# First version of a fused four-layer graph network (three GAT layers, one polynomial-attention layer, residual LayerNorms) in raw Bass with hand-written semaphores

A Trainium2 kernel in raw Bass, reviewed for correctness before it was run.

## The reference

~~~python
import numpy as np
import jax
import jax.numpy as jnp
def _softmax(x, axis=-1):
    return jax.nn.softmax(x, axis=axis)
def _gelu(x):
    return jax.nn.gelu(x, approximate=True)
def _silu(x):
    return jax.nn.silu(x)
def _sigmoid(x):
    return jax.nn.sigmoid(x)
def _layernorm(x, axis=-1, eps=1e-05):
    m = jnp.mean(x, axis=axis, keepdims=True)
    v = jnp.var(x, axis=axis, keepdims=True)
    return (x - m) / jnp.sqrt(v + eps)
def _scatter_add(tgt, idx, src, axis=0):
    return tgt.at[idx].add(src)
def _segment_sum(src, seg, n):
    return jax.ops.segment_sum(src, seg, n)
kernel_name = 'mk_adj_resnorm_d4_adj_r2_c90026'
def setup_inputs(seed: int=0):
    np.random.seed(seed)
    _w = jnp.asarray
    def _rec_inputs():
        import jax
        import jax.numpy as jnp
        _gk = jax.random.key(seed)
        x = -9.806e-05 + 1 * jax.random.normal(jax.random.fold_in(_gk, 1), (2048, 64), jnp.float32)
        _a = jax.random.bernoulli(jax.random.fold_in(_gk, 2), 0.00390625, (2048, 2048))
        _a = jnp.logical_or(_a, jnp.swapaxes(_a, -1, -2))
        _a = jnp.logical_or(_a, jnp.eye(2048, dtype=bool))
        adj = _a.astype(jnp.int32)
        return (x, adj)
    x, adj = _rec_inputs()
    def _L0_gnn_setup():
        import jax, jax.numpy as jnp
        import numpy as np
        ALPHA = 0.2
        NEG_BIG = jnp.float32(-9000000000000000.0)
        key = jax.random.key(seed)
        k1, k2, k3, k4 = jax.random.split(key, 4)
        N, F_IN, F_OUT = (4096, 64, 64)
        inputs = jax.random.normal(k1, (N, F_IN), dtype=jnp.float32)
        adj = jax.random.randint(k2, (N, N), 0, 2, dtype=jnp.int32)
        gain = 1.414
        lim_w = gain * np.sqrt(6.0 / (F_IN + F_OUT))
        W = jax.random.uniform(k3, (F_IN, F_OUT), dtype=jnp.float32, minval=-lim_w, maxval=lim_w)
        lim_a = gain * np.sqrt(6.0 / (2 * F_OUT + 1))
        a = jax.random.uniform(k4, (2 * F_OUT, 1), dtype=jnp.float32, minval=-lim_a, maxval=lim_a)
        return {'inputs': inputs, 'adj': adj, 'W': W, 'a': a}
    _L0_gnn_all = _L0_gnn_setup()
    _L0_gnn_in = {k: v for k, v in _L0_gnn_all.items() if k in ('W', 'a')}
    del _L0_gnn_all
    def _L1_gnn_setup():
        import jax, jax.numpy as jnp
        import numpy as np
        N = 2048
        OUT = 64
        EMB = 8
        K_TAYLOR = 4
        EPS = 1e-12
        key = jax.random.key(seed)
        k1, k2, k3, k4 = jax.random.split(key, 4)
        h = jax.random.normal(k1, (N, OUT), dtype=jnp.float32)
        adj = jax.random.randint(k2, (N, N), 0, 2, dtype=jnp.int32)
        w_k = jax.random.normal(k3, (OUT, EMB), dtype=jnp.float32)
        w_q = jax.random.normal(k4, (OUT, EMB), dtype=jnp.float32)
        return {'h': h, 'adj': adj, 'w_k': w_k, 'w_q': w_q}
    _L1_gnn_all = _L1_gnn_setup()
    _L1_gnn_in = {k: v for k, v in _L1_gnn_all.items() if k in ('w_k', 'w_q')}
    del _L1_gnn_all
    def _L2_gnn_setup():
        import jax, jax.numpy as jnp
        import numpy as np
        ALPHA = 0.2
        NEG_INF = -9000000000000000.0
        key = jax.random.key(seed)
        k1, k2, k3, k4 = jax.random.split(key, 4)
        N, F_IN, F_OUT = (512, 64, 64)
        h = jax.random.normal(k1, (N, F_IN), dtype=jnp.float32)
        adj = jax.random.randint(k2, (N, N), 0, 2, dtype=jnp.int32)
        lim_W = 1.414 * np.sqrt(6.0 / (F_IN + F_OUT))
        W = jax.random.uniform(k3, (F_IN, F_OUT), minval=-lim_W, maxval=lim_W, dtype=jnp.float32)
        lim_a = 1.414 * np.sqrt(6.0 / (2 * F_OUT + 1))
        a = jax.random.uniform(k4, (2 * F_OUT, 1), minval=-lim_a, maxval=lim_a, dtype=jnp.float32)
        return {'h': h, 'adj': adj, 'W': W, 'a': a}
    _L2_gnn_all = _L2_gnn_setup()
    _L2_gnn_in = {k: v for k, v in _L2_gnn_all.items() if k in ('W', 'a')}
    del _L2_gnn_all
    def _L3_gnn_setup():
        import jax, jax.numpy as jnp
        import numpy as np
        N = 4096
        F_IN = 64
        F_OUT = 64
        NEG_SLOPE = 0.01
        MASK_FILL = -1000000000000.0
        key = jax.random.key(seed)
        k1, k2, k3, k4 = jax.random.split(key, 4)
        x = jax.random.normal(k1, (N, F_IN), dtype=jnp.float32)
        adj_matrix = jax.random.randint(k2, (N, N), 0, 2, dtype=jnp.int32)
        W = jax.random.normal(k3, (F_IN, F_OUT), dtype=jnp.float32) * (1.0 / np.sqrt(F_IN))
        a = jax.random.normal(k4, (2 * F_IN, 1), dtype=jnp.float32) * (1.0 / np.sqrt(2 * F_IN))
        return {'x': x, 'adj_matrix': adj_matrix, 'W': W, 'a': a}
    _L3_gnn_all = _L3_gnn_setup()
    _L3_gnn_in = {k: v for k, v in _L3_gnn_all.items() if k in ('W', 'a')}
    del _L3_gnn_all
    return {'x': x, 'adj': adj, 'L0_gnn_W': _L0_gnn_in['W'], 'L0_gnn_a': _L0_gnn_in['a'], 'L1_gnn_w_k': _L1_gnn_in['w_k'], 'L1_gnn_w_q': _L1_gnn_in['w_q'], 'L2_gnn_W': _L2_gnn_in['W'], 'L2_gnn_a': _L2_gnn_in['a'], 'L3_gnn_W': _L3_gnn_in['W'], 'L3_gnn_a': _L3_gnn_in['a']}
def reference(x, adj, L0_gnn_W, L0_gnn_a, L1_gnn_w_k, L1_gnn_w_q, L2_gnn_W, L2_gnn_a, L3_gnn_W, L3_gnn_a):
    import jax
    import jax.numpy as jnp
    def _L0_gnn_ref(inputs, adj, W, a):
        import jax, jax.numpy as jnp
        import numpy as np
        ALPHA = 0.2
        NEG_BIG = jnp.float32(-9000000000000000.0)
        Wh = inputs @ W
        F_out = W.shape[1]
        a_src = a[:F_out, 0]
        a_dst = a[F_out:, 0]
        e = (Wh @ a_src)[:, None] + (Wh @ a_dst)[None, :]
        e = jnp.where(e > 0, e, ALPHA * e)
        scores = jnp.where(adj > 0, e, NEG_BIG)
        attention = jax.nn.softmax(scores, axis=1)
        h_prime = attention @ Wh
        return jax.nn.elu(h_prime)
    def _L1_gnn_ref(h, adj, w_k, w_q):
        import jax, jax.numpy as jnp
        import numpy as np
        N = 2048
        OUT = 64
        EMB = 8
        K_TAYLOR = 4
        EPS = 1e-12
        h = h - h.mean(axis=-1, keepdims=True)
        h = h / jnp.maximum(jnp.linalg.norm(h, axis=-1, keepdims=True), EPS)
        k = h @ w_k
        q = h @ w_q
        scores = k @ q.T / jnp.sqrt(jnp.float32(EMB))
        a_att = jax.nn.softmax(scores, axis=-1)
        a = adj.astype(jnp.float32) * a_att
        a = a / a.sum(axis=-1, keepdims=True)
        result = a
        fact = 1.0
        for i in range(2, K_TAYLOR):
            a = a @ a
            fact = fact * i
            result = result + a / fact
        return result @ h
    def _L2_gnn_ref(h, adj, W, a):
        import jax, jax.numpy as jnp
        import numpy as np
        ALPHA = 0.2
        NEG_INF = -9000000000000000.0
        F_OUT = W.shape[1]
        Wh = h @ W
        a1, a2 = (a[:F_OUT, 0], a[F_OUT:, 0])
        e = (Wh @ a1)[:, None] + (Wh @ a2)[None, :]
        e = jax.nn.leaky_relu(e, negative_slope=ALPHA)
        scores = jnp.where(adj > 0, e, jnp.float32(NEG_INF))
        attention = jax.nn.softmax(scores, axis=1)
        h_prime = attention @ Wh
        return jax.nn.elu(h_prime)
    def _L3_gnn_ref(x, adj_matrix, W, a):
        import jax, jax.numpy as jnp
        import numpy as np
        N = 4096
        F_IN = 64
        F_OUT = 64
        NEG_SLOPE = 0.01
        MASK_FILL = -1000000000000.0
        h = x @ W
        a1 = a[:F_OUT, 0]
        a2 = a[F_OUT:, 0]
        f1 = h @ a1
        f2 = h @ a2
        e = jax.nn.leaky_relu(f1[:, None] + f2[None, :], NEG_SLOPE)
        e = jnp.where(adj_matrix > 0, e, MASK_FILL)
        attention = jax.nn.softmax(e, axis=1)
        h_prime = attention @ h
        return jax.nn.elu(h_prime)
    x = _layernorm(x + _L0_gnn_ref(x, adj, L0_gnn_W, L0_gnn_a), axis=-1)
    x = _layernorm(x + _L1_gnn_ref(x, adj, L1_gnn_w_k, L1_gnn_w_q), axis=-1)
    x = _layernorm(x + _L2_gnn_ref(x, adj, L2_gnn_W, L2_gnn_a), axis=-1)
    x = _layernorm(x + _L3_gnn_ref(x, adj, L3_gnn_W, L3_gnn_a), axis=-1)
    return x
_drawn_inputs = setup_inputs
def setup_inputs(seed=0):
    import zlib
    import numpy as np
    out = dict(_drawn_inputs(seed))
    spreads = {}
    factors = {}
    for name, (base, spread) in spreads.items():
        noise = np.random.default_rng([zlib.crc32(name.encode()), seed]).standard_normal(out[name].shape)
        drawn = base * np.exp(spread * noise) if base else spread * noise
        out[name] = jnp.asarray(drawn.astype(out[name].dtype))
    for name, factor in factors.items():
        out[name] = (out[name] * factor).astype(out[name].dtype)
    return out
~~~

## The kernel

A first version; none has passed the check yet.

The kernel runs all four layers on chip, keeping the adjacency as uint8 and one 2048×2048 fp32 probability matrix in SBUF. The GAT scores are factored as `max(r_i, b_j) * adj` with the remaining exponential folded into the values, so each block costs one DVE instruction and the row sum comes from an extra value column. The attention layer rebuilds fp32-accurate scores from three-way bf16 splits, and applies A, A² and A⁴ to the normalised features by repeated products. ELU, LayerNorm and the next layer's inputs are interleaved with the following group's blocks, ordered by counting semaphores.

~~~python
from contextlib import ExitStack
import concourse.bass as bass
from concourse import mybir
ALU = mybir.AluOpType
ACT = mybir.ActivationFunctionType
F32 = mybir.dt.float32
BF16 = mybir.dt.bfloat16
U8 = mybir.dt.uint8
AX_X = mybir.AxisListType.X
def graph_layers(nc, x_in, adj_in, weights_in, out, slopes):
    PART = 128
    F = 64
    N = x_in.shape[1] // F * PART
    NT = N // PART
    GT = 4
    NG = NT // GT
    GW = GT * PART
    FV = F + 1
    E = 8
    NL = 3
    LW = 2 * F + 2
    STACK = 9 * E
    STACKM = STACK + 3
    SCORE_SCALE = 1.0 / float(E) ** 0.5
    LN_EPS = 1e-5
    NORM_SCALE = 2.0 ** 40
    LN_BOUND = 2.0801
    HALF_LN_SCALE = 0.5 * 40 * 0.6931471805599453
    with ExitStack() as ctx:
        def sb(name, shape, dt):
            return ctx.enter_context(nc.sbuf_tensor(name, shape, dt))
        def sem(name):
            return ctx.enter_context(nc.semaphore(name))
        adj = sb("adj", [PART, NG, NT, GW], U8)
        prob = sb("prob", [PART, NG, NT, GW], F32)
        x = sb("x", [PART, NT, F], F32)
        y = sb("y", [PART, NT, F], F32)
        val = sb("val", [PART, 2, NT, FV], F32)
        wts = sb("wts", [F, NL * LW + 2 * E], F32)
        a_rep = [prob[0:F, 0, al, 0:PART + 2] for al in range(NL)]
        w_src = sb("w_src", [F, NL, PART], F32)
        w_ext = sb("w_ext", [F, NL, F + 2], F32)
        w_dst2 = sb("w_dst2", [F, NL], F32)
        ident = sb("ident", [PART, PART], F32)
        identb = sb("identb", [PART, PART], BF16)
        ones = sb("ones", [F, PART], F32)
        cst = sb("cst", [PART, 4], F32)
        xT = sb("xT", [F, NG, GW], F32)
        r_row = sb("r_row", [PART, NG, GW], F32)
        stackT = r_row[:, :, :].rearrange("p g i -> p (g i)").bitcast(BF16).rearrange("p (w g i) -> p w g i", w=2, g=NG)
        kT, qT = stackT[0:STACKM, 0], stackT[0:STACKM, 1]
        d_col = sb("d_col", [PART, NT], F32)
        b_col = sb("b_col", [PART, 2, NT], F32)
        dmax = sb("dmax", [PART, 1], F32)
        dmax1 = sb("dmax1", [1, 1], F32)
        shift = sb("shift", [PART, NL, 4], F32)
        ln_norm = sb("ln_norm", [PART, NL], F32)
        rinv = sb("rinv", [PART, NT], F32)
        h = sb("h", [PART, 2, GT, F], F32)
        e = sb("e", [PART, 2, GT, F], F32)
        stats = sb("stats", [PART, 2, GT, 6], F32)
        mv = sb("mv", [PART, 2, GT, 2], F32)
        v, lnv, r0, sq, vsq, corr, rstd = (sb(n, [PART, 2, GT], F32) for n in
                                           ("v", "lnv", "r0", "sq", "vsq", "corr", "rstd"))
        kq = sb("kq", [PART, 3, GT, 2 * E], F32)
        kq_part = sb("kq_part", [PART, 3, GT, 2 * E], BF16)
        k_stack = sb("k_stack", [PART, NT, STACKM], BF16)
        q_stack = y[:, :, :].bitcast(BF16)[:, :, 0:STACKM]
        mx = sb("mx", [PART, 3, NT], F32)
        psum = ctx.enter_context(nc.psum_tensor("psum", [PART, 8, 512], F32))
        TR, SRC, WH, MISC = 4, 5, 6, 7
        def acc(b):
            return psum[:, b, 0:GT * FV].rearrange("p (t f) -> p t f", f=FV)
        def wh(b):
            return psum[:, b, 0:GT * (F + 2)].rearrange("p (t f) -> p t f", f=F + 2)
        def tiles(g):
            return slice(g * GT, (g + 1) * GT)
        SLOT = [0, 1, 0]
        x_loaded = sem("x_loaded")
        w_loaded = sem("w_loaded")
        adj_loaded = [sem(f"adj_loaded{n}") for n in range(NG * 4)]
        stored = sem("stored")
        zeroed = sem("zeroed")
        ident_ready = sem("ident_ready")
        consts_ready = sem("consts_ready")
        arep_ready = sem("arep_ready")
        wa_done = sem("wa_done")
        wcopy_ready = sem("wcopy_ready")
        wsq_ready = sem("wsq_ready")
        wnorm_done = sem("wnorm_done")
        lnnorm_ready = sem("lnnorm_ready")
        bound_ready = sem("bound_ready")
        dmax_part = sem("dmax_part")
        dmax_turned = sem("dmax_turned")
        dmax_one = sem("dmax_one")
        dmax_spread = sem("dmax_spread")
        dmax_ready = sem("dmax_ready")
        shift_ready = sem("shift_ready")
        tr_done = sem("tr_done")
        xT_ready = sem("xT_ready")
        wh_done = sem("wh_done")
        src_done = sem("src_done")
        d_ready = sem("d_ready")
        relu_ready = sem("relu_ready")
        r_ready = sem("r_ready")
        b_ready = sem("b_ready")
        weight_ready = sem("weight_ready")
        val_ready = sem("val_ready")
        p_ready = sem("p_ready")
        acc_done = sem("acc_done")
        rinv_ready = sem("rinv_ready")
        h_ready = sem("h_ready")
        neg_ready = sem("neg_ready")
        e_ready = sem("e_ready")
        y0_ready = sem("y0_ready")
        y_ready = sem("y_ready")
        stats_ready = sem("stats_ready")
        mv_ready = sem("mv_ready")
        v_ready = sem("v_ready")
        lnv_ready = sem("lnv_ready")
        r0_ready = sem("r0_ready")
        newton = sem("newton")
        x_ready = sem("x_ready")
        hn_ready = sem("hn_ready")
        kq_done = sem("kq_done")
        kq_step = sem("kq_step")
        stacks_ready = sem("stacks_ready")
        stackT_done = sem("stackT_done")
        stackT_ready = sem("stackT_ready")
        max_scores = sem("max_scores")
        mx_ready = sem("mx_ready")
        m_step = sem("m_step")
        mT_done = sem("mT_done")
        mT_ready = sem("mT_ready")
        scores_done = sem("scores_done")
        exp_done = sem("exp_done")
        pa_ready = sem("pa_ready")
        va_done = sem("va_done")
        va_rinv = sem("va_rinv")
        va_ready = sem("va_ready")
        res_ready = sem("res_ready")
        def norm_at(layer, g):
            if layer == 0:
                return 2 * g
            if layer == "h":
                return 2 * g + 1
            return 2 * NG + (layer - 1) * NG + g
        def turn_at(al, g):
            return {0: 0, "h": 1, 1: 2, 2: 3}[al] * NG + g
        LAYER = [0, 2, 3]
        TERM = [1.0, 0.5, 0.0, 1.0 / 6.0]
        block = ctx.enter_context(nc.Block())
        @block.sync
        def _(sp):
            sp.dma_start(x[:, :, :], x_in.rearrange("p (t f) -> p t f", f=F)).then_inc(x_loaded, 16)
            sp.dma_start(wts[:, :], weights_in).then_inc(w_loaded, 16)
            for g in range(NG):
                sp.wait_ge(x_ready, 3 * NG + g + 1)
                sp.dma_start(out[:, g * GT * F:(g + 1) * GT * F],
                             x[:, tiles(g), :].rearrange("p t f -> p (t f)")).then_inc(stored, 16)
            sp.wait_ge(stored, 16 * NG)
        def norm_pool(pool, i, is_h):
            b = i % 2
            pool.wait_ge(mv_ready, i + 1)
            if is_h:
                pool.tensor_scalar(v[:, b, :], mv[:, b, :, 1], float(F), 1e-24, ALU.mult, ALU.max).then_inc(v_ready, 1)
            else:
                pool.tensor_scalar(v[:, b, :], mv[:, b, :, 1], LN_EPS, None, ALU.add).then_inc(v_ready, 1)
            pool.wait_ge(r0_ready, i + 1)
            pool.tensor_tensor(sq[:, b, :], r0[:, b, :], r0[:, b, :], ALU.mult).then_inc(newton, 1)
            pool.wait_ge(newton, 4 * i + 1)
            pool.tensor_tensor(vsq[:, b, :], sq[:, b, :], v[:, b, :], ALU.mult).then_inc(newton, 1)
            pool.wait_ge(newton, 4 * i + 2)
            pool.tensor_scalar(corr[:, b, :], vsq[:, b, :], -0.5, 1.5, ALU.mult, ALU.add).then_inc(newton, 1)
            pool.wait_ge(newton, 4 * i + 3)
            pool.tensor_tensor(rstd[:, b, :], corr[:, b, :], r0[:, b, :], ALU.mult).then_inc(newton, 1)
        @block.gpsimd
        def _(pool):
            pool.memset(ident[:, :], 0.0).then_inc(zeroed, 1)
            for g in range(NG):
                for c in range(4):
                    pool.dma_start(adj[:, g, 4 * c:4 * c + 4, :],
                                   adj_in[g, :, 4 * c * GW:(4 * c + 4) * GW].rearrange("p (t i) -> p t i", i=GW),
                                   max_dma_last_dim=8192).then_inc(adj_loaded[4 * g + c], 16)
                    if g == 0 and c == 0:
                        pool.wait_ge(zeroed, 1)
                        pool.affine_select(out=ident[:, :], in_=ident[:, :], compare_op=ALU.not_equal, fill=1.0,
                                           base=0, pattern=[[-1, PART]], channel_multiplier=1).then_inc(ident_ready, 1)
            for g in range(NG):
                norm_pool(pool, norm_at(0, g), False)
                norm_pool(pool, norm_at("h", g), True)
            for layer in range(1, 4):
                for g in range(NG):
                    norm_pool(pool, norm_at(layer, g), False)
        def turned_act(act, n, g):
            act.wait_ge(tr_done, n + 1)
            act.activation(xT[:, g, :], psum[0:F, TR, :], ACT.Copy).then_inc(xT_ready, 1)
        def weights_act(act, al, g):
            k = al * NG + g
            act.wait_ge(shift_ready, 3 * (al + 1))
            act.wait_ge(d_ready, k + 1)
            act.activation(b_col[:, al % 2, tiles(g)], d_col[:, tiles(g)], ACT.Exp, bias=shift[:, al, 2:3],
                           scale=1.0 - slopes[al]).then_inc(b_ready, 1)
            act.activation(val[:, SLOT[al], tiles(g), F], d_col[:, tiles(g)], ACT.Exp, bias=shift[:, al, 3:4],
                           scale=slopes[al]).then_inc(weight_ready, 1)
        def row_act(act, al, g):
            k = al * NG + g
            act.wait_ge(src_done, k + 1)
            act.activation(r_row[:, g, :], psum[:, SRC, :], ACT.Relu, bias=shift[:, al, 1:2],
                           scale=1.0 - slopes[al]).then_inc(relu_ready, 1)
            act.wait_ge(relu_ready, k + 1)
            act.activation(r_row[:, g, :], r_row[:, g, :], ACT.Exp, scale=-1.0).then_inc(r_ready, 1)
        def elu_act(act, al, g):
            k = al * NG + g
            act.wait_ge(h_ready, k + 1)
            act.activation(e[:, k % 2], h[:, k % 2], ACT.Relu, scale=-1.0).then_inc(neg_ready, 1)
            act.wait_ge(neg_ready, k + 1)
            act.activation(e[:, k % 2], e[:, k % 2], ACT.Exp, scale=-1.0).then_inc(e_ready, 1)
        def norm_act(act, i, is_h):
            b = i % 2
            act.wait_ge(v_ready, i + 1)
            act.activation(lnv[:, b, :], v[:, b, :], ACT.Ln, scale=NORM_SCALE if is_h else 1.0).then_inc(lnv_ready, 1)
            act.wait_ge(lnv_ready, i + 1)
            act.activation(r0[:, b, :], lnv[:, b, :], ACT.Exp, scale=-0.5,
                           bias=cst[:, 1:2] if is_h else cst[:, 0:1]).then_inc(r0_ready, 1)
        def next_inputs_act(act, al, g):
            turned_act(act, turn_at(al, g), g)
            weights_act(act, al, g)
            row_act(act, al, g)
        def layer1_act(act):
            for g in range(NG):
                for which, dst in ((0, kT), (1, qT)):
                    act.wait_ge(stackT_done, 2 * g + which + 1)
                    act.activation(dst[0:STACKM, g, :], turned_stack(which), ACT.Copy).then_inc(stackT_ready, 1)
            for g in range(NG):
                act.wait_ge(mT_done, g + 1)
                act.activation(kT[0:STACKM, g, :], turned_stack(g % 2), ACT.Copy).then_inc(mT_ready, 1)
            for n in range(NG * NT // 2):
                act.wait_ge(scores_done, n + 1)
                pair = psum[:, 2 + 2 * (n % 3):4 + 2 * (n % 3), :]
                act.activation(pair, pair, ACT.Exp, scale=SCORE_SCALE).then_inc(exp_done, 1)
            for g in range(NG):
                norm_act(act, norm_at(1, g), False)
                next_inputs_act(act, 1, g)
        def turned_stack(which):
            return psum[0:STACKM, [SRC, MISC][which], :].bitcast(BF16)[:, 0:GW]
        @block.scalar
        def _(act):
            act.wait_ge(consts_ready, 1)
            for g in range(NG):
                turned_act(act, turn_at(0, g), g)
            act.wait_ge(wnorm_done, 1)
            act.activation(ln_norm[:, 1:NL], psum[:, MISC, 256:256 + NL - 1], ACT.Ln, bias=cst[:, 2:3]).then_inc(lnnorm_ready, 1)
            act.wait_ge(lnnorm_ready, 1)
            act.activation(shift[:, 1:NL, 0], ln_norm[:, 1:NL], ACT.Exp, scale=0.5, bias=cst[:, 3:4]).then_inc(bound_ready, 1)
            for g in range(NG):
                weights_act(act, 0, g)
            for g in range(NG):
                row_act(act, 0, g)
            for al in range(NL):
                for g in range(NG):
                    elu_act(act, al, g)
                    norm_act(act, norm_at(LAYER[al], g), False)
                    if al == 0:
                        norm_act(act, norm_at("h", g), True)
                        turned_act(act, turn_at("h", g), g)
                    if al == 1:
                        next_inputs_act(act, 2, g)
                if al == 0:
                    layer1_act(act)
        def block_dve(dve, al, g, jt):
            if jt == 0:
                dve.wait_ge(r_ready, al * NG + g + 1)
                if al == 1:
                    dve.wait_ge(va_done, 3 * NG + g + 1)
                if al == 2:
                    dve.wait_ge(acc_done, NG + g + 1)
            if jt % GT == 0:
                dve.wait_ge(b_ready, al * NG + jt // GT + 1)
                if al == 0:
                    dve.wait_ge(adj_loaded[4 * g + jt // 4], 16)
            dve.scalar_tensor_tensor(out=prob[:, g, jt, :], in0=r_row[:, g, :], scalar=b_col[:, al % 2, jt:jt + 1],
                                     in1=adj[:, g, jt, :], op0=ALU.max, op1=ALU.mult).then_inc(p_ready, 1)
        def elu_dve(dve, al, g, step):
            k = al * NG + g
            b = k % 2
            a = acc(g)
            if step == 0:
                dve.wait_ge(acc_done, k + 1)
                dve.reciprocal(rinv[:, tiles(g)], a[:, :, F]).then_inc(rinv_ready, 1)
            if step == 1:
                dve.wait_ge(rinv_ready, k + 1)
                dve.tensor_tensor(h[:, b], a[:, :, 0:F], rinv[:, tiles(g)].unsqueeze(2).to_broadcast([PART, GT, F]),
                                  ALU.mult).then_inc(h_ready, 1)
            if step == 2:
                dve.wait_ge(h_ready, k + 1)
                dve.scalar_tensor_tensor(out=y[:, tiles(g), :], in0=h[:, b], scalar=0.0, in1=x[:, tiles(g), :],
                                         op0=ALU.max, op1=ALU.add).then_inc(y0_ready, 1)
            if step == 3:
                dve.wait_ge(e_ready, k + 1)
                dve.wait_ge(y0_ready, k + 1)
                dve.scalar_tensor_tensor(out=y[:, tiles(g), :], in0=e[:, b], scalar=-1.0, in1=y[:, tiles(g), :],
                                         op0=ALU.add, op1=ALU.add).then_inc(y_ready, 1)
        def norm_dve(dve, i, g, step, src, dst, given, count, done):
            b = i % 2
            if step == 0:
                dve.wait_ge(given, count)
                for q in range(GT):
                    last = dve.bn_stats(stats[:, b, q, :], src[:, g * GT + q, 0:F])
                last.then_inc(stats_ready, 1)
            if step == 1:
                dve.wait_ge(stats_ready, i + 1)
                for q in range(GT):
                    last = dve.bn_aggr(mv[:, b, q, :], stats[:, b, q, :])
                last.then_inc(mv_ready, 1)
            if step == 2:
                dve.wait_ge(mv_ready, i + 1)
                dve.wait_ge(newton, 4 * (i + 1))
                for q in range(GT):
                    last = dve.tensor_scalar(dst[:, g * GT + q, 0:F], src[:, g * GT + q, 0:F], mv[:, b, q, 0:1],
                                             rstd[:, b, q:q + 1], ALU.subtract, ALU.mult)
                last.then_inc(done, 1)
        def layer_norm_dve(dve, layer, g, step):
            norm_dve(dve, norm_at(layer, g), g, step, y, x, y_ready, layer * NG + g + 1, x_ready)
        def d_dve(dve, al, g):
            dve.wait_ge(wh_done, al * NG + g + 1)
            dve.tensor_copy(d_col[:, tiles(g)], wh(g if al == 0 else WH)[:, :, F + 1]).then_inc(d_ready, 1)
        def values_dve(dve, al, g):
            dve.wait_ge(weight_ready, al * NG + g + 1)
            v_g = val[:, SLOT[al], tiles(g), :]
            dve.tensor_tensor(v_g[:, :, 0:F], wh(g if al == 0 else WH)[:, :, 0:F],
                              v_g[:, :, F:F + 1].to_broadcast([PART, GT, F]), ALU.mult).then_inc(val_ready, 1)
        def keys_dve(dve, g):
            src = psum[:, WH, 0:GT * 2 * E].rearrange("p (t f) -> p t f", f=2 * E)
            dve.wait_ge(kq_done, g + 1)
            n = 6 * g
            dve.tensor_copy(kq[:, 0], src).then_inc(kq_step, 1)
            for a in range(3):
                n += 1
                dve.wait_ge(kq_step, n)
                dve.tensor_copy(kq_part[:, a], kq[:, a]).then_inc(kq_step, 1)
                if a < 2:
                    n += 1
                    dve.wait_ge(kq_step, n)
                    dve.tensor_tensor(kq[:, a + 1], kq[:, a], kq_part[:, a], ALU.subtract).then_inc(kq_step, 1)
            dve.wait_ge(kq_step, n + 1)
            ks = k_stack[:, tiles(g), 0:STACK].rearrange("p t (a c e) -> p t a c e", a=3, c=3)
            qs = q_stack[:, tiles(g), 0:STACK].rearrange("p t (a c e) -> p t a c e", a=3, c=3)
            for a in range(3):
                dve.tensor_copy(ks[:, :, a, :, :], kq_part[:, a, :, 0:E].unsqueeze(2).to_broadcast([PART, GT, 3, E]))
                last = dve.tensor_copy(qs[:, :, :, a, :],
                                       kq_part[:, a, :, E:2 * E].unsqueeze(2).to_broadcast([PART, GT, 3, E]))
            last = dve.memset(q_stack[:, tiles(g), STACK:STACKM], 1.0)
            last.then_inc(stacks_ready, 1)
        def group_step_dve(dve, al, g, jt):
            if jt < 4:
                elu_dve(dve, al, g, jt)
            if jt in (4, 5, 8):
                layer_norm_dve(dve, LAYER[al], g, {4: 0, 5: 1, 8: 2}[jt])
            if al == 0 and jt in (9, 10, 13):
                norm_dve(dve, norm_at("h", g), g, {9: 0, 10: 1, 13: 2}[jt], x, val[:, 1], x_ready, g + 1, hn_ready)
            if al == 0 and jt == 15:
                keys_dve(dve, g)
            if al == 1 and jt == 10:
                d_dve(dve, 2, g)
            if al == 1 and jt == 11:
                values_dve(dve, 2, g)
        def product_dve(dve, n, g):
            k = n * NG + g
            a = acc(k % 2)
            dst = val[:, n % 2, tiles(g), 0:F]
            dve.wait_ge(va_done, k + 1)
            if n == 0:
                dve.reciprocal(rinv[:, tiles(g)], a[:, :, F]).then_inc(va_rinv, 1)
                dve.wait_ge(va_rinv, g + 1)
            dve.tensor_tensor(dst, a[:, :, 0:F], rinv[:, tiles(g)].unsqueeze(2).to_broadcast([PART, GT, F]),
                              ALU.mult).then_inc(va_ready, 1)
            if n == 2:
                return
            before = x if n == 0 else y
            dve.wait_ge(va_ready, k + 1)
            if n > 0:
                dve.wait_ge(res_ready, (NG if n == 3 else 0) + g + 1)
            dve.scalar_tensor_tensor(out=y[:, tiles(g), :], in0=dst, scalar=TERM[n], in1=before[:, tiles(g), :],
                                     op0=ALU.mult, op1=ALU.add).then_inc(y_ready if n == 3 else res_ready, 1)
        def layer1_dve(dve):
            for i in range(NT):
                dve.wait_ge(max_scores, i + 1)
                dve.tensor_reduce(mx[:, 0, i:i + 1], psum[:, 4 * (i % 2):4 * (i % 2) + 4, :], mybir.AxisListType.XY,
                                  ALU.max, negate=True).then_inc(mx_ready, 1)
            dve.wait_ge(mx_ready, NT)
            for a in range(3):
                if a:
                    dve.wait_ge(m_step, 2 * a)
                dve.tensor_copy(k_stack[:, :, STACK + a], mx[:, a, :]).then_inc(m_step, 1)
                if a < 2:
                    dve.wait_ge(m_step, 2 * a + 1)
                    dve.tensor_tensor(mx[:, a + 1, :], mx[:, a, :], k_stack[:, :, STACK + a],
                                      ALU.subtract).then_inc(m_step, 1)
            for g in range(NG):
                for c in range(NT // 2):
                    n = g * NT // 2 + c
                    dve.wait_ge(exp_done, n + 1)
                    dve.tensor_tensor(prob[:, g, 2 * c:2 * c + 2, :], psum[:, 2 + 2 * (n % 3):4 + 2 * (n % 3), :],
                                      adj[:, g, 2 * c:2 * c + 2, :], ALU.mult).then_inc(pa_ready, 1)
                    if g > 0 and c == 3:
                        product_dve(dve, 0, g - 1)
            product_dve(dve, 0, NG - 1)
            for n in range(1, 4):
                for g in range(NG):
                    product_dve(dve, n, g)
                    if n == 3:
                        for step in range(3):
                            layer_norm_dve(dve, 1, g, step)
                        d_dve(dve, 1, g)
                        values_dve(dve, 1, g)
        @block.vector
        def _(dve):
            dve.memset(ones[:, :], 1.0)
            dve.memset(cst[:, 0:1], 0.0)
            dve.memset(cst[:, 1:2], HALF_LN_SCALE)
            dve.memset(cst[:, 2:3], 1e-12)
            dve.memset(cst[:, 3:4], LN_BOUND)
            dve.memset(val[:, 1, :, F:FV], 1.0)
            dve.memset(k_stack[:, :, STACK:STACKM], 0.0).then_inc(consts_ready, 1)
            dve.wait_ge(w_loaded, 16)
            for al in range(NL):
                o = al * LW + 2 * F
                dve.tensor_copy(w_ext[:, al, 0:F], wts[:, al * LW:al * LW + F])
                dve.tensor_copy(a_rep[al][:, 0:PART], wts[:, o:o + 1].to_broadcast([F, PART]))
                last = dve.tensor_copy(a_rep[al][:, PART:PART + 2], wts[:, o:o + 2])
            last.then_inc(arep_ready, 1)
            dve.wait_ge(wa_done, 1)
            for al in range(NL):
                wa = psum[0:F, 5 + al, 0:PART + 2]
                dve.tensor_copy(w_src[:, al, :], wa[:, 0:PART])
                last = dve.tensor_copy(w_ext[:, al, F:F + 2], wa[:, PART:PART + 2])
            last.then_inc(wcopy_ready, 1)
            dve.wait_ge(wcopy_ready, 1)
            dve.tensor_tensor(w_dst2[:, :], w_ext[:, :, F + 1], w_ext[:, :, F + 1], ALU.mult).then_inc(wsq_ready, 1)
            dve.wait_ge(ident_ready, 1)
            dve.tensor_copy(identb[:, :], ident[:, :]).then_inc(consts_ready, 1)
            for g in range(NG):
                d_dve(dve, 0, g)
            dve.wait_ge(d_ready, NG)
            dve.tensor_reduce(dmax[:, :], d_col[:, :], AX_X, ALU.max).then_inc(dmax_part, 1)
            dve.wait_ge(dmax_turned, 1)
            dve.tensor_reduce(dmax1[:, :], psum[0:1, MISC, 0:PART], AX_X, ALU.max).then_inc(dmax_one, 1)
            dve.wait_ge(dmax_spread, 1)
            dve.tensor_copy(shift[:, 0, 0:1], psum[:, MISC, 384:385]).then_inc(dmax_ready, 1)
            dve.wait_ge(dmax_ready, 1)
            for al in range(NL):
                if al == 1:
                    dve.wait_ge(bound_ready, 1)
                c = shift[:, al, 0:1]
                dve.tensor_scalar(shift[:, al, 1:2], c, 1.0 - slopes[al], None, ALU.mult).then_inc(shift_ready, 1)
                dve.tensor_scalar(shift[:, al, 2:3], c, slopes[al] - 1.0, None, ALU.mult).then_inc(shift_ready, 1)
                dve.tensor_scalar(shift[:, al, 3:4], c, -slopes[al], None, ALU.mult).then_inc(shift_ready, 1)
            for g in range(NG):
                values_dve(dve, 0, g)
            for al in range(NL):
                for g in range(NG):
                    for jt in range(NT):
                        block_dve(dve, al, g, jt)
                        if g > 0:
                            group_step_dve(dve, al, g - 1, jt)
                        elif al == 2:
                            group_step_dve(dve, 1, NG - 1, jt)
                if al != 1:
                    for jt in range(NT):
                        group_step_dve(dve, al, NG - 1, jt)
                if al == 0:
                    layer1_dve(dve)
        def turn_pe(pe, n, src, g, given, count):
            pe.wait_ge(given, count)
            if n > 0:
                pe.wait_ge(xT_ready, n)
            for q in range(GT):
                last = pe.transpose(psum[0:F, TR, q * PART:(q + 1) * PART], src[:, g * GT + q, 0:F], ident[:, :])
            last.then_inc(tr_done, 1)
        def wh_pe(pe, al, g):
            k = al * NG + g
            pe.wait_ge(xT_ready, turn_at(al, g) + 1)
            if al > 0 and g > 0:
                pe.wait_ge(val_ready, k)
            for q in range(GT):
                last = pe.matmul(wh(g if al == 0 else WH)[:, q, :], xT[:, g, q * PART:(q + 1) * PART], w_ext[:, al, :],
                                 start=(q == 0), stop=(q == GT - 1), skip_group_check=True)
            last.then_inc(wh_done, 1)
        def src_pe(pe, al, g):
            k = al * NG + g
            if k > 0:
                pe.wait_ge(relu_ready, k)
            pe.matmul(psum[:, SRC, :], w_src[:, al, :], xT[:, g, :], start=True, stop=True).then_inc(src_done, 1)
        def group_pe(pe, al, g):
            if al == 0:
                turn_pe(pe, turn_at("h", g), val[:, 1], g, hn_ready, g + 1)
                pe.wait_ge(xT_ready, turn_at("h", g) + 1)
                if g > 0:
                    pe.wait_ge(stacks_ready, g)
                for q in range(GT):
                    last = pe.matmul(psum[:, WH, q * 2 * E:(q + 1) * 2 * E], xT[:, g, q * PART:(q + 1) * PART],
                                     wts[:, NL * LW:NL * LW + 2 * E], start=(q == 0), stop=(q == GT - 1),
                                     skip_group_check=True)
                last.then_inc(kq_done, 1)
            if al == 1:
                turn_pe(pe, turn_at(2, g), x, g, x_ready, 2 * NG + g + 1)
                wh_pe(pe, 2, g)
                src_pe(pe, 2, g)
        def group_sums_pe(pe, al, g):
            for jt in range(NT):
                pe.wait_ge(p_ready, (al * NG + g) * NT + jt + 1)
                if jt % GT == 0:
                    pe.wait_ge(val_ready, al * NG + jt // GT + 1)
                if jt == 0 and al == 0:
                    pe.wait_ge(val_ready, NG)
                if jt == 0 and al == 1:
                    pe.wait_ge(va_ready, 4 * NG)
                if jt == 0 and al == 2:
                    pe.wait_ge(h_ready, NG + g + 1)
                for q in range(GT):
                    last = pe.matmul(acc(g)[:, q, :], prob[:, g, jt, q * PART:(q + 1) * PART], val[:, SLOT[al], jt, :],
                                     start=(jt == 0 and q == 0), stop=(jt == NT - 1 and q == GT - 1),
                                     skip_group_check=True)
                if jt == 11:
                    if g > 0:
                        group_pe(pe, al, g - 1)
                    elif al == 2:
                        group_pe(pe, 1, NG - 1)
            last.then_inc(acc_done, 1)
        def turn_stack_pe(pe, which, g, stack):
            for q in range(GT):
                last = pe.transpose(turned_stack(which)[:, q * PART:(q + 1) * PART], stack[:, g * GT + q, :], identb[:, :])
            return last
        def layer1_pe(pe):
            for g in range(NG):
                pe.wait_ge(stacks_ready, g + 1)
                if g == 0:
                    pe.wait_ge(relu_ready, NG)
                for which, stack in ((0, k_stack), (1, q_stack)):
                    if g > 0:
                        pe.wait_ge(stackT_ready, 2 * g - 1 + which)
                    turn_stack_pe(pe, which, g, stack).then_inc(stackT_done, 1)
            pe.wait_ge(stackT_ready, 2 * NG)
            for i in range(NT):
                if i == 0:
                    pe.wait_ge(h_ready, NG)
                if i > 1:
                    pe.wait_ge(mx_ready, i - 1)
                for c in range(NG):
                    last = pe.matmul(psum[:, 4 * (i % 2) + c, :], kT[0:STACK, i // GT, (i % GT) * PART:(i % GT + 1) * PART],
                                     qT[0:STACK, c, :], start=True, stop=True)
                last.then_inc(max_scores, 1)
            for g in range(NG):
                pe.wait_ge(m_step, 5)
                if g > 1:
                    pe.wait_ge(mT_ready, g - 1)
                turn_stack_pe(pe, g % 2, g, k_stack).then_inc(mT_done, 1)
            pe.wait_ge(mT_ready, NG)
            for g in range(NG):
                for c in range(NT // 2 + 2):
                    if c < NT // 2:
                        n = g * NT // 2 + c
                        if n > 2:
                            pe.wait_ge(pa_ready, n - 2)
                        for a in range(2):
                            jt = 2 * c + a
                            last = pe.matmul(psum[:, 2 + 2 * (n % 3) + a, :],
                                             qT[:, jt // GT, (jt % GT) * PART:(jt % GT + 1) * PART], kT[:, g, :],
                                             start=True, stop=True)
                        last.then_inc(scores_done, 1)
                    if c >= 2:
                        pe.wait_ge(pa_ready, g * NT // 2 + c - 1)
                        if c == 2 and g > 1:
                            pe.wait_ge(va_ready, g - 1)
                        for a in range(2):
                            jt = 2 * (c - 2) + a
                            for q in range(GT):
                                last = pe.matmul(acc(g % 2)[:, q, :], prob[:, g, jt, q * PART:(q + 1) * PART],
                                                 val[:, 1, jt, :], start=(jt == 0 and q == 0),
                                                 stop=(jt == NT - 1 and q == GT - 1), skip_group_check=True)
                last.then_inc(va_done, 1)
            for n in range(1, 4):
                for g in range(NG):
                    k = n * NG + g
                    pe.wait_ge(va_ready, k - 1)
                    for q in range(GT):
                        for jt in range(NT):
                            if g == 0 and q == 0 and jt % GT == 0:
                                pe.wait_ge(va_ready, (n - 1) * NG + jt // GT + 1)
                            last = pe.matmul(acc(k % 2)[:, q, 0:F], prob[:, g, jt, q * PART:(q + 1) * PART],
                                             val[:, (n + 1) % 2, jt, 0:F], start=(jt == 0 and q == 0),
                                             stop=(jt == NT - 1 and q == GT - 1), skip_group_check=True)
                    last.then_inc(va_done, 1)
                    if n == 3 and g > 0:
                        inputs_pe(pe, 1, g - 1)
            inputs_pe(pe, 1, NG - 1)
        def inputs_pe(pe, al, g):
            turn_pe(pe, turn_at(al, g), x, g, x_ready, NG * LAYER[al] + g + 1)
            wh_pe(pe, al, g)
            src_pe(pe, al, g)
        @block.tensor
        def _(pe):
            pe.wait_ge(arep_ready, 1)
            pe.wait_ge(w_loaded, 16)
            for al in range(NL):
                last = pe.matmul(psum[0:F, 5 + al, 0:PART + 2], wts[:, al * LW + F:al * LW + 2 * F], a_rep[al],
                                 start=True, stop=True)
            last.then_inc(wa_done, 1)
            pe.wait_ge(ident_ready, 1)
            pe.wait_ge(x_loaded, 16)
            pe.wait_ge(wcopy_ready, 1)
            for g in range(NG):
                turn_pe(pe, turn_at(0, g), x, g, x_loaded, 16)
                wh_pe(pe, 0, g)
            pe.wait_ge(wsq_ready, 1)
            pe.wait_ge(consts_ready, 1)
            pe.matmul(psum[:, MISC, 256:256 + NL - 1], ones[:, :], w_dst2[:, 1:NL], start=True, stop=True).then_inc(wnorm_done, 1)
            pe.wait_ge(dmax_part, 1)
            pe.wait_ge(lnnorm_ready, 1)
            pe.transpose(psum[0:1, MISC, 0:PART], dmax[:, :], ident[:, :]).then_inc(dmax_turned, 1)
            pe.wait_ge(dmax_one, 1)
            pe.matmul(psum[:, MISC, 384:385], ones[0:1, :], dmax1[:, :], start=True, stop=True).then_inc(dmax_spread, 1)
            for g in range(NG):
                src_pe(pe, 0, g)
            for al in range(NL):
                for g in range(NG):
                    group_sums_pe(pe, al, g)
                if al == 0:
                    group_pe(pe, 0, NG - 1)
                    layer1_pe(pe)
def kernel(x, adj, L0_gnn_W, L0_gnn_a, L1_gnn_w_k, L1_gnn_w_q, L2_gnn_W, L2_gnn_a, L3_gnn_W, L3_gnn_a):
    import numpy as np
    import concourse.bacc as bacc
    from concourse import mybir as _mybir
    from concourse.bass_utils import run_bass_kernel_spmd
    n, f = x.shape
    part, group = 128, 512
    x_rows = np.ascontiguousarray(np.asarray(x).reshape(n // part, part, f).transpose(1, 0, 2)).reshape(part, -1)
    adj_t = np.ascontiguousarray(np.asarray(adj).T.reshape(n // part, part, n // group, group).transpose(2, 1, 0, 3))
    adj_t = adj_t.reshape(n // group, part, -1)
    columns = []
    for w, a in ((L0_gnn_W, L0_gnn_a), (L2_gnn_W, L2_gnn_a), (L3_gnn_W, L3_gnn_a)):
        w, a = np.asarray(w), np.asarray(a)
        columns += [w, w.T, a.reshape(2, f).T]
    weights = np.ascontiguousarray(np.concatenate(columns + [np.asarray(L1_gnn_w_k), np.asarray(L1_gnn_w_q)], axis=1))
    nc = bacc.Bacc("TRN2", target_bir_lowering=False, num_devices=1)
    arrays = {"x_rows": x_rows, "adj_t": adj_t, "weights": weights}
    args = [nc.dram_tensor(name, a.shape, _mybir.dt.from_np(a.dtype), kind="ExternalInput").ap()
            for name, a in arrays.items()]
    out = nc.dram_tensor("out_rows", x_rows.shape, _mybir.dt.float32, kind="ExternalOutput").ap()
    graph_layers(nc, *args, out, slopes=(0.2, 0.2, 0.01))
    got = run_bass_kernel_spmd(nc, [arrays], core_ids=[0]).results[0]["out_rows"]
    return np.ascontiguousarray(np.asarray(got).reshape(part, n // part, f).transpose(1, 0, 2)).reshape(n, f)
~~~

## The check

The check is the build for the chip, then a run in the instruction-level simulator with its race detector on. The run must end, and the outputs must be finite and agree with the reference within bounds. The ways it can end:

A. it passes
B. a data race: two accesses to the same memory (SBUF, PSUM or DRAM) that nothing orders, a PSUM bank conflict among them
C. a semaphore race: a wait that different increments can meet, or an increment or clear that is not ordered with a wait and can change what the wait sees
D. deadlock or hang: instructions wait on each other for ever, whether the build finds the cycle, the simulator stops, or the run times out
E. NaN or inf turns up in an output or on the way
F. wrong values: finite, but they differ from the reference by more than the check allows
G. a read of memory that was never written or still holds another tile's data, or an access out of bounds
H. the build refuses the kernel: no space, an operand or instruction that the hardware rules do not allow, or a check of the builder such as low-precision accumulation
I. the chip stops the program with an error

## The review, before the run

**Space and shapes.** N=2048, NT=16, NG=4. SBUF comes to about 210.8 KB per partition with each tensor padded to 32 bytes, against about 212,800 usable: tight, but it fits. There are fewer than 80 semaphores, and PSUM uses exactly eight banks. The weight blocks (W, Wᵀ, two columns of a) match `LW = 130`. The adjacency cast goes through the gpsimd queue, the path the Trainium skill's DMA page requires for a cast.

**Aliases.**
- `a_rep` lives in `prob`. DVE waits on `wa_done` before the first block overwrites it.
- `stackT` lives in `r_row`. PE passes `p_ready` 64 before the stack transposes, so DVE has finished reading `r_row` before ACT writes `kT`.
- `q_stack` lives in `y`. Group g's `y` is consumed by LayerNorm at jt=8 and overwritten at jt=15.

**PSUM banks.**
- TR is guarded by `xT_ready`, SRC by `relu_ready`, WH by `stacks_ready` for the key/query products and by `val_ready` in `wh_pe` for `al > 0` and `g > 0`.
- The max pass alternates banks 0–3 and 4–7, with `mx_ready >= i-1`.
- The score pass rotates three pairs, with `pa_ready >= n-2`.
- `acc(k % 2)` waits on `va_ready >= k-1`. Each reuse is covered.

**Same-engine chains.** `kq_step` advances 6 per group, `m_step` ends at 5, and `newton` advances 4 per norm. The waits match. The v, r0, rstd, mv and stats double buffers are closed through `newton` and `mv_ready`.

**Numerics.** The shifted exponentials are algebraically right, and c bounds d_j (ln 8.005 for normalised rows). `TERM = [1, .5, 0, 1/6]` matches a, a², a⁴. The `NORM_SCALE` factor is cancelled by `HALF_LN_SCALE`.

**Layer 0 progress.** PE at (g, jt=11) needs `hn_ready` for g-1. DVE supplies it at jt=13 of the same loop without needing anything later from PE. `keys_dve` at jt=15 then finds `kq_done`. No cycle.

**Layer 1 handover, the least trusted place.** `x_ready` rises once per group per LayerNorm: 1–4 for layer 0, 5–8 for layer 1, 9–12 for layer 2, 13–16 for layer 3. The store agrees (`3 * NG + g + 1`), and so does the al=2 turn in `group_pe` (`2 * NG + g + 1`).

The inputs for al=1 are x after layer 1, so the right count is `NG + g + 1`, which is 5 for g=0. The code is:

`turn_pe(pe, turn_at(al, g), x, g, x_ready, NG * LAYER[al] + g + 1)`

`LAYER = [0, 2, 3]`, and the call is `inputs_pe(pe, 1, g - 1)`. With al=1 and g=0 it waits for 4·2+0+1 = 9, the count of layer 2's own norm. `LAYER[al]` names the norm that follows attention al, not the one that feeds it.

The state when PE gets there, at n=3 after the g=1 products:
- DVE has run `product_dve(dve, 3, 0)` and `layer_norm_dve(dve, 1, 0, step)`, so `x_ready` is 5. It then enters `d_dve(dve, 1, 0)`, which waits for `wh_done` 5.
- `wh_done` is 4. The fifth increment is in `wh_pe(pe, 1, 0)`, directly behind the blocked turn on PE.
- ACT has done `norm_act` for that group and waits in `turned_act` for `tr_done` 9, also behind PE.
- Pool waits for `mv_ready` of the next norm, and SP for `x_ready` 13.

`x_ready` can reach 9 only through al=1's group sums, which come later on PE. No other instruction increments it. PE and DVE wait on each other for ever, whatever the timing.

**Could something fail earlier?** Everything before that point (setup, layer 0, max pass, score pass, products n=0 to 2) traced clean for ordering. All 75 stack columns are initialised: 72 by the copies in `keys_dve`, the last three by the `k_stack` memset and the ones columns of `q_stack`. No VectorE instruction takes two PSUM tensors, and no GpSimd instruction touches PSUM. A builder refusal over SBUF space or an operand form is the main alternative.

Chances: A 2%, B 4%, C 1%, D 86%, E 1%, F 1%, G 1%, H 4%, I 0%.

Forecast: D

## The result

The version deadlocked.

~~~text
DeadlockException: Deadlock detected!
simulate(): machine quiescent with 21 timeline(s) still parked — deadlock:
  core 0 I-1224: parked on SemWait { wait: SyncWait { sync_type: semaphore, id: 137, ant_name: Some("wh_done"), wait_mode: sem_ge_imm, wait_value: Some(5), wait_reg: None }, receive_overhead_ns: 7 }
  core 0 I-1226: parked on DeviceAcquire { device: Engine { engine: DVE, component: WAIT_STAGE }, role: OTHER, parts: DeviceParts { mask: 65535, mode: 0 } }
  core 0 I-1228: parked on DeviceAcquire { device: Engine { engine: DVE, component: WAIT_STAGE }, role: OTHER, parts: DeviceParts { mask: 65535, mode: 0 } }
  core 0 I-1230: parked on DeviceAcquire { device: Engine { engine: DVE, component: WAIT_STAGE }, role: OTHER, parts: DeviceParts { mask: 65535, mode: 0 } }
  core 0 I-177: parked on SemWait { wait: SyncWait { sync_type: semaphore, id: 154, ant_name: Some("mv_ready"), wait_mode: sem_ge_imm, wait_value: Some(10), wait_reg: None }, receive_overhead_ns: 35 }
  core 0 I-179: parked on DeviceAcquire { device: Engine { engine: Pool, component: WAIT_STAGE }, role: OTHER, parts: DeviceParts { mask: 65535, mode: 0 } }
  core 0 I-181: parked on DeviceAcquire { device: Engine { engine: Pool, component: WAIT_STAGE }, role: OTHER, parts: DeviceParts { mask: 65535, mode: 0 } }
  core 0 I-183: parked on DeviceAcquire { device: Engine { engine: Pool, component: WAIT_STAGE }, role: OTHER, parts: DeviceParts { mask: 65535, mode: 0 } }
  core 0 I-185: parked on DeviceAcquire { device: Engine { engine: Pool, component: WAIT_STAGE }, role: OTHER, parts: DeviceParts { mask: 65535, mode: 0 } }
  core 0 I-187: parked on DeviceAcquire { device: Engine { engine: Pool, component: WAIT_STAGE }, role: OTHER, parts: DeviceParts { mask: 65535, mode: 0 } }
  core 0 I-189: parked on DeviceAcquire { device: Engine { engine: Pool, component: WAIT_STAGE }, role: OTHER, parts: DeviceParts { mask: 65535, mode: 0 } }
  core 0 I-191: parked on DeviceAcquire { device: Engine { engine: Pool, component: WAIT_STAGE }, role: OTHER, parts: DeviceParts { mask: 65535, mode: 0 } }
  core 0 I-193: parked on DeviceAcquire { device: Engine { engine: Pool, component: WAIT_STAGE }, role: OTHER, parts: DeviceParts { mask: 65535, mode: 0 } }
  core 0 I-201: parked on DeviceAcquire { device: Engine { engine: Pool, component: ISSUE_QUEUE }, role: OTHER, parts: DeviceParts { mask: 65535, mode: 0 } }
  core 0 I-3341: parked on SemWait { wait: SyncWait { sync_type: semaphore, id: 159, ant_name: Some("x_ready"), wait_mode: sem_ge_i
~~~

## The repair

A later version passed the same check. Against the failing version:

~~~diff
--- before.py
+++ after.py
@@ -522,7 +522,7 @@
                     last = pe.matmul(acc(g)[:, q, :], prob[:, g, jt, q * PART:(q + 1) * PART], val[:, SLOT[al], jt, :],
                                      start=(jt == 0 and q == 0), stop=(jt == NT - 1 and q == GT - 1),
                                      skip_group_check=True)
-                if jt == 11:
+                if jt == (13 if al == 0 else 8):
                     if g > 0:
                         group_pe(pe, al, g - 1)
                     elif al == 2:
@@ -596,7 +596,7 @@
                         inputs_pe(pe, 1, g - 1)
             inputs_pe(pe, 1, NG - 1)
         def inputs_pe(pe, al, g):
-            turn_pe(pe, turn_at(al, g), x, g, x_ready, NG * LAYER[al] + g + 1)
+            turn_pe(pe, turn_at(al, g), x, g, x_ready, NG * (LAYER[al] - 1) + g + 1)
             wh_pe(pe, al, g)
             src_pe(pe, al, g)
         @block.tensor
~~~

## Which parts matter

Each of these was run through the same check:

- only the part of the repair at lines 525 to 525 (from `if jt == 11:`) of the failing version: deadlocked, as before
- only the part of the repair at lines 599 to 599 (from `turn_pe(pe, turn_at(al, g), x, g, x_ready, NG * LAYER[al] + g + 1)`) of the failing version: deadlocked, as before

## Why

The version contains two deadlocks. The run stopped at the first, and the second lay behind it.

**First deadlock.** In `layer1_pe`, at `n == 3` after the `g == 1` products, PE calls `inputs_pe(pe, 1, 0)`. It runs `turn_pe(pe, turn_at(al, g), x, g, x_ready, NG * LAYER[al] + g + 1)`. With `LAYER = [0, 2, 3]` the count is 4·2+0+1 = 9. Each layer's norm raises `x_ready` by 4, so the layer-1 output of group 0 is marked by 5, and 9 marks layer 2's first norm.

Code order on DVE: `product_dve(dve, 3, 0)`, the layer-1 norm (`x_ready` = 5), then `d_dve(dve, 1, 0)`, which waits for `wh_done` 1·4+0+1 = 5. The layer-2 norm comes later, in the `al == 1` blocks. Code order on PE: the turn, then `wh_pe(pe, 1, 0)`, which gives `wh_done` 5. PE waits for a later DVE instruction, and DVE waits for a later PE instruction.

The tool agrees: `wh_done` is parked at 5. Pool's `mv_ready` is parked at 10, which is `norm_at(1, 1) + 1`, so norm 8 had its statistics. The listing is cut off before the `x_ready` value, and SP also waits on that semaphore, so that line alone does not identify PE.

**Second deadlock.** Take `al == 1`, `g == 1`, with the count corrected. On DVE the order is block 10, then `group_step_dve` at `if al == 1 and jt == 10:`, which calls `d_dve(dve, 2, 0)` and waits for `wh_done` 9, and only then block 11. On PE, `if jt == 11:` stands after the jt = 11 matmuls, and `group_pe` there issues the `wh_pe(pe, 2, g)` that gives 9.

Before those matmuls PE waits for `p_ready` (4+1)·16+11+1 = 92. DVE has issued (4+1)·16+11 = 91. Block 11 is behind DVE's wait, so neither engine can move.

**The repair.** `NG * (LAYER[al] - 1) + g + 1` gives 5 and removes the first cycle. `inputs_pe` is called only with `al = 1`, so no other wait changes.

The 8 in `if jt == (13 if al == 0 else 8):` removes the second cycle. From DVE, PE then needs nothing later than `p_ready` 89 and the `x_ready` 9 given in step 8; the copy between the turn and `wh_pe` (`xT_ready`) is ACT's. It issues `wh_pe` without needing block 11. The same line serves `al == 2`, `g == 0`, where `group_pe(pe, 1, NG - 1)` faces the same DVE step at jt = 10.

Both changes are cures: what each of these waits needs is now produced without anything that stands behind the wait. The runs decide that both are needed, since each alone still deadlocked and the two together passed.

The 13 for `al == 0` has nothing to do with either cycle. At 11, PE waits for `hn_ready`, which DVE gives at jt = 13 without needing anything PE issues after that wait. The failing run also got past layer 0, since DVE was parked at `wh_done` 5. A repair that keeps 11 for `al == 0` should therefore pass too, but that was not run. By the code any trip up to 10 would break the second cycle; also not run.

**Not settled.** No message is shown for the two partial runs. The second deadlock's place is counted from the code, and the runs agree with it.

## On a chip

The chip would hang as well, at the same place on every run, because the waits name counts that no reachable instruction produces. This rests on the code's counts and on the Trainium skill's "Debugging Trainium Hangs", which lists an unsatisfiable set of semaphore waits as a cause of kernel hangs; no chip run is shown.

## The review in hindsight

The letter and the first cycle were right. The deciding step was to list what `x_ready` counts per layer and put numbers into `NG * LAYER[al] + g + 1`. That gave 9 where 5 was due. The review then placed DVE at `wh_done` 5 and Pool at the next `mv_ready`, and the tool shows both.

It has a real flaw: it missed the second deadlock. It wrote "and so does the al=2 turn in `group_pe`", and so closed that turn on its count alone. Under "Layer 0 progress" it did compare PE's jt = 11 with DVE's jt = 13 and jt = 15, but only for `al == 0`.

The same comparison for `al == 1` is not in the review. Setting `if al == 1 and jt == 10:` with its `d_dve(dve, 2, g)` beside `if jt == 11:` shows DVE waiting before block 11 for something PE does only after block 11.

The closing question, "Could something fail earlier?", also looked only ahead of the first stop. The correction the review implied, count 5 alone, is the partial run on line 599, which still deadlocked.

## What to carry to other kernels

When one engine interleaves side work into numbered steps of a loop and another engine supplies it from its own step, write both step orders side by side for every layer. The supplier's step must not need a step that the waiter issues after its wait. When a semaphore counts on across layers, work out each wait's number from what must already have happened, and check which layer an index table names: the one before or the one after. After finding one deadlock, keep tracing past it, since a run that stops at the first need not show the next; here each half of the repair alone still deadlocked.
